# A change to a kernel

A Trainium2 kernel in raw Bass. Each change is traced through the code before it is run; then its result is given, and at the end why.

## The inputs

From the reference program:

~~~python
kernel_name = 'mk_flamingo_gated_d4_seqx_r4_87e1f9'
~~~

The reference program's inputs, by name, type and shape:

~~~text
x: float32 [2, 1024, 256]
ctx_1024: float32 [2, 77, 256]
mask_1x1xSxS2_ik0: int32 [1, 1, 1024, 77]
g_xattn: float32 [4]
g_ffn: float32 [4]
L0_xattn_Wq: float32 [256, 256]
L0_xattn_bq: float32 [256]
L0_xattn_Wk: float32 [256, 256]
L0_xattn_bk: float32 [256]
L0_xattn_Wv: float32 [256, 256]
L0_xattn_bv: float32 [256]
L0_xattn_Wo: float32 [256, 256]
L0_xattn_bo: float32 [256]
L0_ffn_gate_w: float32 [16, 256]
L0_ffn_Wg: float32 [16, 512, 256]
L0_ffn_Wu: float32 [16, 512, 256]
L0_ffn_Wd: float32 [16, 256, 512]
L0_ffn_Ws_g: float32 [512, 256]
L0_ffn_Ws_u: float32 [512, 256]
L0_ffn_Ws_d: float32 [256, 512]
L1_xattn_Wq: float32 [64, 256]
L1_xattn_bq: float32 [64]
L1_xattn_Wk: float32 [64, 256]
L1_xattn_bk: float32 [64]
L1_xattn_Wv: float32 [256, 256]
L1_xattn_bv: float32 [256]
L1_ffn_w1: float32 [1024, 256]
L1_ffn_conv_w: float32 [1024, 1, 3]
L1_ffn_conv_b: float32 [1024]
L1_ffn_w2: float32 [256, 1024]
L2_xattn_W: float32 [256, 256]
L2_xattn_b: float32 [256]
L2_ffn_w_up: float32 [1024, 256]
L2_ffn_w_down: float32 [256, 1024]
L3_xattn_w_q: float32 [256, 256]
L3_xattn_w_k: float32 [256, 256]
L3_xattn_w_v: float32 [256, 256]
L3_xattn_w_o: float32 [256, 256]
L3_ffn_wg: float32 [8, 256]
L3_ffn_w1: float32 [8, 512, 256]
L3_ffn_w3: float32 [8, 512, 256]
L3_ffn_w2: float32 [8, 256, 512]
~~~

## The kernel

This version passes the check below. Parts that the changes do not touch are left out, as marked.

~~~python
from contextlib import ExitStack
import numpy as np
import concourse.bass as bass
from concourse import mybir
F32 = mybir.dt.float32
F32R = mybir.dt.float32r
BF16 = mybir.dt.bfloat16
F16 = mybir.dt.float16
I32 = mybir.dt.int32
U32 = mybir.dt.uint32
ALU = mybir.AluOpType
ACT = mybir.ActivationFunctionType
AX = mybir.AxisListType
P = 128
B, S, D = 2, 1024, 256
NT = B * S // P
TB = S // P
# ... lines 18 to 21 left out
LN_EPS = 1e-5
# ... lines 23 to 25 left out
class Steps:
    def __init__(self, sem, base=0):
        self.sem, self.base, self.n = sem, base, 0
    def did(self, ins):
        self.n += 1
        return ins.then_inc(self.sem, 1)
    def last(self):
        return self.base + self.n
class Core:
    pass
def sbuf(nc, ctx, name, shape, dt=F32):
    _used[name] = _used.get(name, 0) + 1
    name = f"{name}_{_used[name]}"
    return ctx.enter_context(nc.sbuf_tensor(name, shape, dt))
def semaphores(nc, ctx, prefix, names):
    made = [ctx.enter_context(nc.semaphore(prefix + n)) for n in names.split()]
    _made.extend(made)
    return made
# ... lines 44 to 68 left out
    K.ps = ctx.enter_context(nc.psum_tensor("ps", [P, 8, 512], F32))
    K.x = sbuf(nc, ctx, "x_sb", [P, NT, D])
    K.xn = sbuf(nc, ctx, "xn_sb", [P, NT, D])
    K.ident = sbuf(nc, ctx, "ident", [P, P])
    K.identb = sbuf(nc, ctx, "identb", [P, P], BF16)
    K.zeros = sbuf(nc, ctx, "zeros", [P, D])
    K.ones = sbuf(nc, ctx, "ones", [P, P])
    K.head8 = sbuf(nc, ctx, "head8", [P, 8])
    K.headmask = sbuf(nc, ctx, "headmask", [P, 4])
    K.headpair = sbuf(nc, ctx, "headpair", [P, 2])
    K.own = sbuf(nc, ctx, "own", [P, CHUNKS * 3])
    K.powers = sbuf(nc, ctx, "powers", [P, 2, NT])
    K.npow, K.hpow = K.powers[:, 0, :], K.powers[:, 1, :]
    K.gate = sbuf(nc, ctx, "gates", [P, 2, 4])
    K.ctx_nat = sbuf(nc, ctx, "ctx_nat", [L, B, D])
    K.ctxT = sbuf(nc, ctx, "ctxT", [P, KT, B * L])
    K.st = sbuf(nc, ctx, "bn_st", [P, NT, 6])
    K.nv = sbuf(nc, ctx, "norm_vec", [P, 10, NT])
    K.x_in = semaphores(nc, ctx, "x_in", "0 1 2 3")
# ... lines 88 to 156 left out
class Weights:
    def __init__(self, nc, ctx, ins):
        self.nc, self.ctx, self.ins, self.loads = nc, ctx, ins, []
# ... lines 160 to 163 left out
    def rows(self, name):
        src = self.ins[name].rearrange("(k p) o -> p k o", p=P)
        return self.add(name, list(src.shape), src)
    def experts(self, name):
        src = self.ins[name].rearrange("e (k p) o -> p e k o", p=P)
# ... lines 169 to 176 left out
class Rows:
    def __init__(self, nc, ctx, K, tag, groups, made=None):
        self.K, self.groups = K, groups
        self.s_vec, self.s_pow, self.s_shift, self.by_dve, self.by_act = made or semaphores(
            nc, ctx, tag, "vec pow shift by_dve by_act")
    def moments(self, dve, g):
        nv, st = self.K.nv, self.K.st
        lo, hi = self.groups[g]
# ... lines 185 to 196 left out
    def root(self, pool, g):
        nv = self.K.nv
        lo, hi = self.groups[g]
        pool.wait_ge(self.s_vec, 7 * g + 7)
        pool.tensor_tensor(nv[:, 7, lo:hi], nv[:, 6, lo:hi], self.K.npow[:, lo:hi], ALU.pow).then_inc(self.s_pow, 1)
    def shift(self, dve, g):
        nv = self.K.nv
        lo, hi = self.groups[g]
# ... lines 205 to 207 left out
    def on_dve(self, dve, lo, hi):
        K, nv = self.K, self.K.nv
# ... lines 210 to 212 left out
    def on_act(self, act, lo, hi):
        K, nv = self.K, self.K.nv
# ... lines 215 to 217 left out
def multihead(nc, ctx, K, tag, layer, wq, wk, wv, wo, k_in, v_in, q_in, rest_in, bq=None, bk=None, bvc=None, bo=None,
# ... lines 219 to 227 left out
    ps = K.ps
    groups = [(4 * g, 4 * g + 4) for g in range(4)] if first else [(0, 4), (4, NT)]
    norm = Rows(nc, ctx, K, tag + "n_", groups)
    with ExitStack() as c:
# ... lines 232 to 261 left out
        with nc.Block(no_gpsimd_drain=True) as block:
# ... lines 263 to 421 left out
            def _(act):
# ... lines 423 to 426 left out
                def copy_queries(b, half, banks):
                    for ct in range(KT):
                        act.wait_ge(q_ps, 4 * b + 2 * half + ct + 1)
                        dst = qT[:, ct, half * 512:(half + 1) * 512]
# ... lines 431 to 605 left out
class AlignSide:
    GROUPS = [(0, TB), (TB, NT)]
    def __init__(self, K, wT, wn, bc, loaded, a, cr, eo, bcb, sems, row_sems):
        self.K, self.wT, self.wn, self.bc, self.loaded = K, wT, wn, bc, loaded
        self.a, self.cr, self.eo, self.bcb = a, cr, eo, bcb
        self.s_e, self.s_eb, self.s_bc, self.s_a, self.s_ab, self.stat, self.by_pool, self.s_tr, self.s_copied = sems
        self.norm = Rows(None, None, K, "", self.GROUPS, row_sems)
# ... lines 613 to 616 left out
        K, ps = self.K, self.K.ps
# ... lines 618 to 634 left out
        ps = self.K.ps
# ... lines 636 to 647 left out
    def rows_on_pool(self, pool, lo, hi):
        K, nv = self.K, self.K.nv
# ... lines 650 to 657 left out
        K = self.K
# ... lines 659 to 666 left out
        K = self.K
# ... lines 668 to 682 left out
class TernaryWeights:
    F = 1024
    FT = F // P
    def __init__(self, K, ins, raw, tu, wv, part, sems):
        self.K, self.tu, self.wv, self.part = K, tu, wv, part
# ... lines 688 to 690 left out
        for n, name in enumerate(("L2_ffn_w_up", "L2_ffn_w_down")):
            src = ins[name].rearrange("(k p) o -> p k o", p=P)
# ... lines 693 to 695 left out
        for dst, src in self.loads:
# ... lines 697 to 719 left out
def align_and_ternary(nc, ctx, K, tag, side, tw, layer, prefetch):
    F, FT, W = tw.F, tw.FT, 512
    NG = B * S // W
    ps = K.ps
    with ExitStack() as c:
        sm = sbuf(nc, c, tag + "sm", [P, NG, 4, L])
        pT = sbuf(nc, c, tag + "pT", [L, 2, W])
        table = sbuf(nc, c, tag + "table", [P, 2])
# ... lines 728 to 735 left out
        vec = sbuf(nc, c, tag + "vec", [P, NG, 5, 4])
# ... lines 737 to 756 left out
        with nc.Block(no_gpsimd_drain=True) as block:
# ... lines 758 to 1041 left out
            def _(pool):
# ... lines 1043 to 1046 left out
                def root(g):
                    pool.wait_ge(vstep, 3 * g + 1)
                    pool.tensor_tensor(vec[:, g, 1, :], vec[:, g, 0, :], K.hpow[:, 0:4], ALU.pow).then_inc(rms, 1)
                side.norm.root(pool, 1)
                pool.wait_ge(side.norm.s_pow, 2)
# ... lines 1052 to 1061 left out
            def _(dve):
                def front(g):
# ... lines 1064 to 1072 left out
                    dve.tensor_tensor(sm[:, g, :, :], sm[:, g, :, :], av[:, g, 0, :].unsqueeze(2).broadcast_to([P, 4, L]),
                                      ALU.subtract).then_inc(a_in, 1)
                fac = Steps(a_fac)
                def weigh(g):
# ... lines 1077 to 1080 left out
                    dve.wait_ge(a_fac, fac.last())
                    fac.did(dve.tensor_scalar(av[:, g, 3, :], av[:, g, 2, :], gate_a, None, ALU.mult))
                    dve.wait_ge(a_fac, fac.last())
                def attended(g, u):
# ... lines 1085 to 1093 left out
                    for t in (2 * n, 2 * n + 1):
                        dve.bn_stats(K.st[:, t, :], K.x[:, t, :]).then_inc(a_st, 1)
                def down_signs(i):
                    cols = slice(W * i, W * (i + 1))
                    if i:
                        dve.wait_ge(tw.s_set, tw.steps.last())
                    tw.signs(dve, 1, td, free, cols)
                def moments(g):
                    nv, st = K.nv, K.st
# ... lines 1103 to 1108 left out
                    dve.wait_ge(n_vec, v.last())
                    v.did(dve.tensor_scalar(nv[:, 3, t], nv[:, 0, t], 0.5, None, ALU.mult))
                    v.did(dve.tensor_tensor(nv[:, 4, t], nv[:, 1, t], nv[:, 1, t], ALU.mult))
                    dve.wait_ge(n_vec, v.last())
                    v.did(dve.scalar_tensor_tensor(nv[:, 5, t], nv[:, 4, t], D / 4.0, nv[:, 2, t], ALU.mult, ALU.add))
                    dve.wait_ge(n_vec, v.last())
                    v.did(dve.tensor_scalar(spread[:, 0, 0, t], nv[:, 5, t], 1.0 / D, LN_EPS, ALU.mult, ALU.add))
                    v.did(dve.tensor_scalar(spread[:, 0, 1, t], nv[:, 5, t], 1.0 / D, None, ALU.mult))
                def scale_rows(g):
                    nv = K.nv
# ... lines 1119 to 1122 left out
                    dve.wait_ge(n_scale, s.last())
                    s.did(dve.tensor_scalar(nv[:, 1, t], nv[:, 0, t], 1e-8, None, ALU.add))
                    dve.wait_ge(n_scale, s.last())
                    s.did(dve.reciprocal(nv[:, 2, t], nv[:, 1, t]))
                    dve.wait_ge(n_scale, s.last())
                    s.did(dve.tensor_tensor(spread[:, 1, 0, t], nv[:, 2, t], spread[:, 1, 0, t], ALU.mult))
                    dve.wait_ge(n_scale, s.last())
                    s.did(dve.scalar_tensor_tensor(spread[:, 1, 1, t], nv[:, 3, t], -1.0, spread[:, 1, 0, t], ALU.mult, ALU.mult))
                def low_part(u):
                    dve.wait_ge(x_hi, u + 1)
                    hi = xh[:, :, 2 * u * P:(2 * u + 2) * P]
                    dve.tensor_tensor(xl[:, :, 2 * u * P:(2 * u + 2) * P],
                                      ps[:, 6 + u % 2, :].rearrange("p (k c) -> p k c", k=KT), hi.bitcast(F32),
                                      ALU.subtract).then_inc(x_lo, 1)
                def split(g, f):
                    n = g * FT + f
                    dve.wait_ge(h_sb, n + 1)
# ... lines 1140 to 1146 left out
                    dve.tensor_tensor(hl[g % 2][:, f, :], h[:, n % 4, :], hh[g % 2][:, f, :].bitcast(F32),
                                      ALU.subtract).then_inc(h_lo, 1)
# ... lines 1149 to 1154 left out
                def root(g):
                    dve.wait_ge(q_ps, g + 1)
                    dve.tensor_scalar(vec[:, g, 0, :], ps[:, 3, 4 * g:4 * g + 4], 1.0 / F, None, ALU.mult).then_inc(vstep, 1)
# ... lines 1158 to 1175 left out
                dve.wait_ge(side.stat, NT)
# ... lines 1177 to 1297 left out
class GateAhead:
    GROUPS = [(0, 4), (4, 8), (8, 12), (12, 14), (14, 16)]
    LOGITS = 4
    def __init__(self, nc, ctx, K, tag, E, gw, gw_in, xn_dram):
        self.K, self.E, self.gw, self.gw_in, self.xn_dram = K, E, gw, gw_in, xn_dram
        self.norm = Rows(nc, ctx, K, tag + "n_", self.GROUPS)
        self.lgT = sbuf(nc, ctx, tag + "lgT", [96, 512])
        self.n_out = 4 * 16
        self.stat, self.tr, self.turned, self.lg_ps, self.lg_sb, self.l_ps, self.rows_out = semaphores(
            nc, ctx, tag, "stat tr turned lg_ps lg_sb l_ps rows_out")
    def sync(self, sp, x_done):
        K = self.K
# ... lines 1310 to 1319 stand in the diff
    def vector(self, dve, n):
        for g, (lo, hi) in enumerate(self.GROUPS[:4]):
            if n == hi:
                dve.wait_ge(self.stat, hi)
                self.norm.moments(dve, g)
            if n in (hi + 1, hi + 2) and hi - lo == 4:
                dve.wait_ge(self.norm.s_pow, g + 1)
                self.norm.on_dve(dve, lo + 2 * (n - hi - 1), lo + 2 * (n - hi))
            if n == hi + 1 and hi - lo == 2:
                dve.wait_ge(self.norm.s_pow, g + 1)
                self.norm.on_dve(dve, lo, hi)
    def vector_end(self, dve):
        lo, hi = self.GROUPS[4]
        dve.wait_ge(self.stat, hi)
        self.norm.moments(dve, 4)
        dve.wait_ge(self.norm.s_pow, 5)
        self.norm.on_dve(dve, lo, hi)
# ... lines 1337 to 1340 left out
    def tensor(self, pe, n, s_used):
        if n in self.TURNS:
            u = self.TURNS[n]
            pe.wait_ge(self.norm.by_dve, 2 * u + 2)
# ... lines 1345 to 1351 left out
            m.then_inc(self.tr, 1)
    def tensor_end(self, pe):
        K, ps = self.K, self.K.ps
        def last_rows(u):
            pe.wait_ge(self.norm.by_dve, 2 * u + 2)
            for t in (2 * u, 2 * u + 1):
                for k in range(KT):
                    m = pe.transpose(ps[:, u - 4, (2 * k + t % 2) * P:(2 * k + t % 2 + 1) * P],
                                     K.xn[:, t, k * P:(k + 1) * P], K.ident[:, :])
            m.then_inc(self.tr, 1)
        def last_logits(u):
            pe.wait_ge(self.turned, u + 1)
            for t in (2 * u, 2 * u + 1):
                for k in range(KT):
                    m = pe.matmul(ps[:, self.LOGITS, (t - 12) * P + 96:(t - 12) * P + 96 + self.E], K.xnT[:, k, t * P:(t + 1) * P],
                                  self.gw[:, k, 0:self.E], start=(k == 0), stop=(k == KT - 1), skip_group_check=True)
            return m
        pe.wait_ge(*self.gw_in)
        pe.wait_ge(self.turned, 6)
        for k in range(KT):
            for q in range(3):
# ... lines 1373 to 1382 stand in the diff
    def scalar(self, act, n):
        K = self.K
        if n in self.TURNS:
            u = self.TURNS[n]
            act.wait_ge(self.tr, u + 1)
# ... lines 1388 to 1390 left out
    def scalar_end(self, act):
        K = self.K
        def copy_rows(u):
            act.wait_ge(self.tr, u + 1)
# ... lines 1395 to 1397 left out
        act.activation(self.lgT[:, :], K.ps[0:96, 0, :], ACT.Copy).then_inc(self.lg_sb, 1)
        copy_rows(6)
        copy_rows(7)
class RouteAhead(GateAhead):
    def __init__(self, nc, ctx, K, tag, E, gw, gw_in, xn_dram, out_rows):
# ... lines 1403 to 1405 left out
        self.NTILE = (2 * B * S + E * (P - 1)) // P
        NTILE = self.NTILE
# ... lines 1408 to 1410 left out
        self.jrow = sbuf(nc, ctx, tag + "jrow", [P, NTILE])
        self.lane_i = sbuf(nc, ctx, tag + "lane_i", [P, P], I32)
        self.tok_i = sbuf(nc, ctx, tag + "tok_i", [P, NT], I32)
        self.tok = sbuf(nc, ctx, tag + "tok", [P, NT])
        self.dump_i = sbuf(nc, ctx, tag + "dump_i", [P, 1], I32)
        self.dump = sbuf(nc, ctx, tag + "dump", [P, 1])
        self.tri = sbuf(nc, ctx, tag + "tri", [P, P])
        self.trib = sbuf(nc, ctx, tag + "trib", [P, P], BF16)
# ... lines 1419 to 1425 stand in the diff
    def rows_of_x(self, sp, x_done, q, rows, tiles):
        sp.wait_ge(x_done, 4 * q + 4)
        sp.dma_start(self.out_rows[rows, :].rearrange("(t p) d -> p t d", p=P), self.K.x[:, tiles, :]).then_inc(self.rows_out, 16)
    def gpsimd(self, pool):
        pool.iota(self.rev_i[:, :], [[-1, 8]], base=8, channel_multiplier=0).then_inc(self.table, 1)
        pool.iota(self.jrow_i[:, :], [[1, self.NTILE]], base=0, channel_multiplier=0).then_inc(self.table, 1)
        pool.iota(self.lane_i[:, :], [[1, P]], base=0, channel_multiplier=0).then_inc(self.table, 1)
        pool.iota(self.tok_i[:, :], [[P, NT]], base=1, channel_multiplier=1).then_inc(self.table, 1)
        pool.iota(self.dump_i[:, :], [[1, 1]], base=B * S + 1, channel_multiplier=1).then_inc(self.table, 1)
        pool.affine_select(out=self.tri[:, :], in_=self.K.ones[:, :], compare_op=ALU.is_ge, fill=0.0, base=-1,
                           pattern=[[1, P]], channel_multiplier=-1).then_inc(self.table, 1)
        pool.memset(self.ev[:, :, :], 0.0).then_inc(self.table, 1)
# ... lines 1438 to 1443 stand in the diff
                     (self.trib, self.tri),
                     (self.onesb, self.K.ones)):
            dve.tensor_copy(f[:, :], i[:, :]).then_inc(self.table_f, 1)
    def vector(self, dve, n):
        if n == 2:
            self.tables(dve)
        super().vector(dve, n)
class SigmoidAttention:
    GROUPS = [(0, 4), (4, 8), (8, 12), (12, 14), (14, 16)]
    QK = 64
    def __init__(self, nc, ctx, K, tag, layer, wqn, wk, wv, bq, bk, bv, loaded, spare):
        self.K, self.wqn, self.wk, self.wv, self.bq, self.bk, self.bv, self.loaded = K, wqn, wk, wv, bq, bk, bv, loaded
        self.norm = Rows(nc, ctx, K, tag + "n_", self.GROUPS)
# ... lines 1457 to 1461 left out
        (self.s_k, self.s_kb, self.s_v, self.s_vb, self.s_a, self.s_ab, self.stat, self.tr, self.turned, self.s_ps, self.s_z,
         self.s_y, self.s_x) = semaphores(nc, ctx, tag, "k kb v vb a ab stat tr turned s_ps z y x")
        self.gate = K.gate[:, 0, layer:layer + 1]
    def keys_tensor(self, pe):
        K, ps, QK = self.K, self.K.ps, self.QK
# ... lines 1467 to 1483 left out
        ps, QK = self.K.ps, self.QK
# ... lines 1485 to 1493 left out
    def turn_rows(self, pe, u, *free):
        K = self.K
# ... lines 1496 to 1502 left out
        m.then_inc(self.tr, 1)
    def copy_rows(self, act, u):
        K = self.K
        act.wait_ge(self.tr, u + 1)
# ... lines 1507 to 1509 left out
        K, b = self.K, g * 512 // S
# ... lines 1511 to 1533 left out
    def residual(self, dve, n, stat):
        K = self.K
# ... lines 1536 to 1539 left out
        for t in (2 * n, 2 * n + 1):
            dve.bn_stats(K.st[:, t, :], K.x[:, t, :]).then_inc(stat, 1)
class BitFfn:
    GROUPS = [(0, 4), (4, 8), (8, 12), (12, 16)]
# ... lines 1544 to 1547 left out
    def __init__(self, nc, ctx, K, tag, layer, ins, wneg, xd, act_s, side, tw, free):
        self.K, self.wneg, self.xd, self.act_s = K, wneg, xd, act_s
        self.side, self.tw, self.free = side, tw, free
        F, FT = self.F, self.FT
        self.norm = Rows(nc, ctx, K, tag + "n_", self.GROUPS)
# ... lines 1553 to 1556 left out
        for n, name in enumerate(("L1_ffn_w1", "L1_ffn_w2")):
            src = ins[name].rearrange("(k p) o -> p k o", p=P)
# ... lines 1559 to 1571 left out
        self.vec = sbuf(nc, ctx, tag + "vec", [P, 3, NT])
# ... lines 1573 to 1577 left out
        (self.loaded, self.s_part, self.s_set, self.s_const, self.s_sum, self.stat, self.s_amax, self.s_max, self.s_xm, self.s_deq,
         self.x_ps, self.xh_sb, self.xl_sb, self.h_ps, self.y0, self.tap, self.y_sb, self.a_sb, self.t_ps, self.t_step,
         self.sc_ready, self.qf_sb, self.u_ps, self.u_sb, self.y_ps, self.x_done) = semaphores(
# ... lines 1581 to 1592 left out
    def sync(self, sp):
        for dst, src in self.loads:
            sp.dma_start(dst, src).then_inc(self.loaded, 16)
# ... lines 1596 to 1630 left out
    def moments(self, dve, g):
        dve.wait_ge(self.stat, self.GROUPS[g][1])
# ... lines 1633 to 1636 left out
    def largest(self, dve, g):
        lo, hi = self.GROUPS[g]
# ... lines 1639 to 1641 left out
        dve.wait_ge(self.s_amax, s.last())
        s.did(dve.tensor_scalar(a[:, 1, :], a[:, 0, :], 1e-5, 1.0 / 127, ALU.max, ALU.mult))
        dve.wait_ge(self.s_amax, s.last())
        dve.reciprocal(a[:, 2, :], a[:, 1, :]).then_inc(self.s_max, 1)
    def quantise(self, act, g):
        act.wait_ge(self.s_max, g + 1)
        for t in range(*self.GROUPS[g]):
            act.activation(self.xd[:, t, :], self.K.xn[:, t, :], ACT.Identity, bias=self.magic[:, 0:1],
                           scale=self.vec[:, 2, t:t + 1]).then_inc(self.s_xm, 1)
# ... lines 1651 to 1670 left out
    def low_part(self, dve, u):
        dve.wait_ge(self.xh_sb, u + 1)
        cols = slice(u % 4 * 2 * P, (u % 4 * 2 + 2) * P)
        hi = self.xh[u // 4][:, :, cols]
        dve.tensor_tensor(self.xl[u // 4][:, :, cols],
                          self.K.ps[:, self.bank(u), :].rearrange("p (k c) -> p k c", k=KT), hi.bitcast(F32),
                          ALU.subtract).then_inc(self.xl_sb, 1)
# ... lines 1678 to 1699 left out
    def taps(self, dve, n):
# ... lines 1701 to 1706 left out
        dve.scalar_tensor_tensor(y[:, 0:S - 1], h[:, 1:S], self.cws[:, f, 2:3], y[:, 0:S - 1], ALU.mult,
                                 ALU.add).then_inc(self.y_sb, 1)
    def silu(self, act, n):
        act.wait_ge(self.y_sb, n + 1)
# ... lines 1711 to 1737 left out
    def scale(self, dve, b, i):
# ... lines 1739 to 1742 left out
        dve.wait_ge(self.t_step, t.last())
# ... lines 1744 to 1747 left out
    def scaled(self, act, b, i):
# ... lines 1749 to 1764 left out
        K, n = self.K, b * TB + i
# ... lines 1766 to 1796 left out
def expert_choice_ffn(nc, ctx, K, tag, ahead, buf, layer, acc_dram, nxt, make_bit, make_side, next_weights, old, cleared):
    E, F = 16, 512
    CAP = S * 2 // E
    FT = F // P
    NS, FIRST = B * S // 256, 6
    W = 2 * P
    ps = K.ps
# ... lines 1804 to 1806 left out
    with ExitStack() as c:
        lg = sbuf(nc, c, tag + "lg", [P, NT, E])
        sc = sbuf(nc, c, tag + "sc", [P, TB, B, E])
        vec = sbuf(nc, c, tag + "vec", [P, 3, NT])
# ... lines 1811 to 1839 left out
        with nc.Block(no_gpsimd_drain=True) as block:
            @block.sync
            def _(sp):
# ... lines 1843 to 1854 left out
                with sp.Fori(1, E // 2) as pair:
                    e = 2 * pair
                    for p in range(2):
# ... lines 1858 to 1861 left out
                        dst, src, sem = buf.down_load(e + p, p)
# ... lines 1863 to 1956 left out
            def _(pe):
# ... lines 1958 to 1998 left out
                def tokens(p):
                    return [xgT[p][:, k, :] for k in range(KT)]
# ... lines 2001 to 2029 left out
                last = E // 2 - 1
# ... lines 2031 to 2282 left out
            def _(dve):
                dve.sem_inc(h_sb, 2)
                for p in range(2):
                    dve.sem_inc(out_dma[p], 32)
                s = Steps(smx)
                def then(ins):
                    s.did(ins)
                    dve.wait_ge(smx, s.last())
                dve.wait_ge(ahead.l_ps, 1)
                logits = ps[:, ahead.LOGITS, :].rearrange("p (i c e) -> p c i e", i=4, c=4)[:, :, :, 0:E]
                best = vec[:, 0, :].rearrange("p (c i) -> p c i", c=4)
                then(dve.tensor_reduce(best, logits, AX.X, ALU.max))
                dve.tensor_tensor(lg[:, :, :].rearrange("p (c i) e -> p c i e", c=4), logits,
                                  best.unsqueeze(3).broadcast_to([P, 4, 4, E]), ALU.subtract).then_inc(exp_in, 1)
# ... lines 2297 to 2304 left out
                def pick(step):
                    r, part = step // 3, step % 3
                    best = tw[:, 8 * r:8 * r + 8]
# ... lines 2308 to 2310 left out
                    elif part == 1:
                        dve.max_index(ti[:, 8 * r:8 * r + 8], best, left).then_inc(rnd, 1)
                    else:
                        then(dve.match_replace(va[1 - r % 2][:, :], best, left, -1.0))
                        if r == 0:
                            dve.sem_inc(rnd, 1)
                def hidden(n, p):
# ... lines 2318 to 2320 left out
                    dve.tensor_tensor(hT[p][:, :, :].rearrange("p a c -> p (a c)"), ge[p][:, :],
                                      ps[:, 2:4, :].rearrange("p a c -> p (a c)"), ALU.mult).then_inc(h_sb, 1)
                step = 0
# ... lines 2324 to 2340 left out
                def weighed(e, p):
                    dve.wait_ge(y_ps, e + p + FIRST + 3)
# ... lines 2343 to 2346 left out
                    m.then_inc(y_sb, 1)
                for e in range(0, E, 2):
# ... lines 2349 to 2352 left out
                    if e == 0:
                        for p in range(2):
                            dve.wait_ge(out_dma[p], 32 + 32 * FIRST // 2)
# ... lines 2356 to 2368 left out
                def moments(q):
                    dve.wait_ge(acc_in[q], 16)
                    for t in range(4 * q, 4 * q + 4):
                        dve.bn_stats(K.st[:, t, :], K.x[:, t, :]).then_inc(nxt.stat, 1)
                    dve.wait_ge(nxt.stat, 4 * q + 4)
                    nxt.norm.moments(dve, q)
                def complete_shared(p):
# ... lines 2376 to 2380 left out
                    for t in (12 + 2 * p, 13 + 2 * p):
                        dve.bn_stats(K.st[:, t, :], K.x[:, t, :]).then_inc(nxt.stat, 1)
                    dve.wait_ge(nxt.stat, 14 + 2 * p)
# ... lines 2384 to 2482 left out
                bit.signs(dve, 2)
                bit.signs(dve, 3)
                bit.residual(dve, 1, 5)
                bit.residual(dve, 1, 6)
                bit.residual(dve, 1, 7)
# ... lines 2488 to 2493 stand in the diff
    xn_dram, out_rows = ahead.xn_dram, ahead.out_rows
    gate = K.gate[:, 1, layer:layer + 1]
    with ExitStack() as r:
        take = sbuf(nc, r, tag + "take", [P, NTILE], U32)
        give = sbuf(nc, r, tag + "give", [P, NTILE], U32)
        weight = sbuf(nc, r, tag + "weight", [P, NTILE])
        te = sbuf(nc, r, tag + "te", [1, NTILE], I32)
        oh = sbuf(nc, r, tag + "oh", [P, TOP, NT, E])
        both = sbuf(nc, r, tag + "both", [P, NT, E], BF16)
        tmp = sbuf(nc, r, tag + "tmp", [P, 2, NT, E])
        at = sbuf(nc, r, tag + "at", [P, TOP, NT, E])
        vec = sbuf(nc, r, tag + "vec", [P, 8, NT])
        slf = sbuf(nc, r, tag + "slf", [P, TOP, NT])
        hi = sbuf(nc, r, tag + "hi", [P, TOP, NT])
        lo = sbuf(nc, r, tag + "lo", [P, TOP, NT], F16)
        gwt = sbuf(nc, r, tag + "gwt", [P, 3, TOP, NT])
        part = sbuf(nc, r, tag + "part", [P, 3, TOP, NT], BF16)
# ... lines 2511 to 2516 stand in the diff
        cmp = sbuf(nc, r, tag + "cmp", [1, NTILE, E])
        cnt = sbuf(nc, r, tag + "cnt", [1, NTILE])
        room = K.room[:, :, :].rearrange("p a c -> p (a c)")
        s1, hid = ([room[:, (2 * n + i) * F:(2 * n + i + 1) * F] for i in range(2)] for n in range(2))
        xs, xsT = ([room[:, 6 * F + (2 * n + i) * D:6 * F + (2 * n + i + 1) * D] for i in range(2)] for n in range(2))
# ... lines 2522 to 2530 stand in the diff
        TOTAL, RANK, SLOT, WEIGHT = 4, 5, 6, 5
        assert NTILE % 2
        with nc.Block(no_gpsimd_drain=True) as block:
            @block.sync
            def _(sp):
                for dst, src in w2_loads:
                    sp.dma_start(dst, src).then_inc(w2_in, 16)
# ... lines 2538 to 2540 left out
            def _(pool):
                def gather(j):
                    pool.indirect_dma_start(xs[j % 2][:, :], None, xn_dram[:, :],
                                            bass.IndirectOffsetOnAxis(ap=take[:, j:j + 1], axis=0)).then_inc(x_in[j % 2], 16)
                pool.sem_inc(yo_free, 2)
                pool.wait_ge(ahead.rows_out, ahead.n_out)
                pool.wait_ge(take_rdy, 1)
                gather(0)
                gather(1)
# ... lines 2550 to 2555 stand in the diff
                        pool.wait_ge(xt_ps, j + 3)
                        gather(j + 4)
                    pool.wait_ge(y_sb, j + 3)
                    if j:
                        pool.wait_ge(y_out[(j - 1) % 2], 16 * ((j - 1) // 2 + 1))
                        pool.sem_inc(yo_free, 1)
                    pool.indirect_dma_start(out_rows[:, :], bass.IndirectOffsetOnAxis(ap=give[:, j:j + 1], axis=0),
# ... lines 2563 to 2566 left out
            def _(pe):
                def keep_busy(n):
                    for _ in range(n):
                        pe.matmul(ps[:, UP1[0], :], K.ident[:, :], K.x[:, 0:2, :].rearrange("p t d -> p (t d)"),
                                  start=True, stop=True)
                pe.sem_inc(y_ps, 2)
                keep_busy(2)
# ... lines 2574 to 2593 stand in the diff
                        m = pe.transpose(ps[:, X_BANK, n * P:(n + 1) * P], xs[p][:, n * P:(n + 1) * P], K.ident[:, :])
                    m.then_inc(xt_ps, 1)
                def expert_of(j):
                    where = te[0:1, j:j + 1] if isinstance(j, int) else te[0:1, bass.ds(j, 1)]
                    return pe.value_load(where, min_val=0, max_val=E - 1)
# ... lines 2599 to 2605 left out
                def down(j, p, e):
                    pe.wait_ge(h_sb, j + 3)
                    pe.wait_ge(y_sb, j + 2)
# ... lines 2609 to 2612 left out
                def slot_weights():
                    pe.wait_ge(w_rdy, 1)
# ... lines 2615 to 2619 left out
                    m.then_inc(w_ps, 1)
                def tile(j, p, before, there, between=None, early=False):
                    pe.wait_ge(xt_sb, j + 1)
# ... lines 2623 to 2628 left out
                    pe.wait_ge(h_sb, j + 1)
                    up(j, p, 1, UP3, up_ps)
                    if there is not None:
                        pe.wait_ge(xt_sb, j + 2)
# ... lines 2633 to 2636 left out
                pe.wait_ge(te_rdy, 1)
                pe.wait_ge(xt_sb, 1)
                pe.wait_ge(silu, 1)
                up(0, 0, 0, UP1, h1_ps)
                turn(1, 16)
                pe.wait_ge(h_sb, 1)
# ... lines 2643 to 2648 stand in the diff
                with pe.Fori(1, (NTILE - 3) // 2) as k:
                    tile(2 * k + 1, 1, True, 16 * k + 32)
                    tile(2 * k + 2, 0, True, 16 * k + 48)
                tile(NTILE - 2, 1, True, None)
                tile(NTILE - 1, 0, False, None, early=True)
                down(NTILE - 1, 0, expert_of(NTILE - 1))
            @block.scalar
            def _(act):
                act.wait_ge(far, 1)
                act.activation(vec[:, 3, :], vec[:, 2, :], ACT.Exp).then_inc(ratio, 1)
# ... lines 2659 to 2664 left out
                def gated(j, p):
                    act.wait_ge(h1_ps, j + 1)
                    act.wait_ge(h_sb, j + 1)
# ... lines 2668 to 2674 left out
                act.sem_inc(silu, 2)
                act.wait_ge(ahead.rows_out, ahead.n_out)
                act.wait_ge(K.experts_in, 16 * n_up)
                act.wait_ge(te_rdy, 1)
# ... lines 2679 to 2689 left out
            def _(dve):
                s = Steps(step)
                def then(ins):
                    s.did(ins)
                    dve.wait_ge(step, s.last())
                def wide(v):
                    return v.unsqueeze(2).broadcast_to([P, NT, E])
                def per_expert(v):
                    return v.unsqueeze(1).broadcast_to([P, NT, E])
                dve.wait_ge(ahead.table_f, 6)
                dve.wait_ge(ahead.l_ps, 1)
                logits = ps[:, ahead.LOGITS, :].rearrange("p (i c e) -> p c i e", i=4, c=4)[:, :, :, 0:E]
                split = tmp[:, 0, :, :].rearrange("p (c i) e -> p c i e", c=4)
                s.did(dve.tensor_copy(split, logits))
                best, next_best = vec[:, 0, :], vec[:, 1, :]
                then(dve.tensor_reduce(best.rearrange("p (c i) -> p c i", c=4), logits, AX.X, ALU.max))
                src = tmp[:, 0, :, :]
                for n, top in enumerate((best, next_best)):
                    if n:
                        then(dve.tensor_reduce(top, src, AX.X, ALU.max))
                    then(dve.tensor_tensor(at[:, 0, :, :], src, wide(top), ALU.is_equal))
                    then(dve.tensor_tensor(at[:, 1, :, :], at[:, 0, :, :], per_expert(ahead.rev[:, :]), ALU.mult))
                    then(dve.tensor_reduce(vec[:, 4, :], at[:, 1, :, :], AX.X, ALU.max))
                    then(dve.tensor_tensor(oh[:, n, :, :], at[:, 1, :, :], wide(vec[:, 4, :]), ALU.is_equal))
                    if n == 0:
# ... lines 2715 to 2730 stand in the diff
                                       tmp[:, 0, :, :].unsqueeze(1).broadcast_to([P, TOP, NT, E]), ALU.mult))
                then(dve.tensor_reduce(slf[:, :, :], at[:, :, :, :], AX.X, ALU.add))
                then(dve.tensor_scalar(hi[:, :, :], slf[:, :, :], 1.0 / P, (P - 1.0) / (2 * P), ALU.mult, ALU.subtract))
                then(dve.tensor_scalar(hi[:, :, :], hi[:, :, :], MAGIC, MAGIC, ALU.add, ALU.subtract))
# ... lines 2735 to 2745 stand in the diff
                                      ahead.lanes[:, :, :], ALU.is_equal).then_inc(cells, 1)
                then(dve.tensor_tensor(cmp[:, :, :], ev[0:1, 2, 1:E + 1].unsqueeze(1).broadcast_to([1, NTILE, E]),
                                       ahead.jrow[0:1, :].unsqueeze(2).broadcast_to([1, NTILE, E]), ALU.is_le))
                then(dve.tensor_reduce(cnt[:, :], cmp[:, :, :], AX.X, ALU.add))
# ... lines 2750 to 2756 stand in the diff
                    if a < 2:
                        then(dve.tensor_tensor(gwt[:, a + 1, :, :], gwt[:, a, :, :], part[:, a, :, :], ALU.subtract))
# ... lines 2759 to 2769 stand in the diff
                    dve.wait_ge(y_ps, j + 1)
                    dve.tensor_tensor(hid[p][:, :], s1[p][:, :], ps[:, UP3[p], :], ALU.mult).then_inc(h_sb, 1)
                def give_back(j, p):
                    dve.wait_ge(y_ps, j + 3)
                    dve.wait_ge(yo_free, j + 1)
                    of_tile = weight[:, j:j + 1] if isinstance(j, int) else weight[:, bass.ds(j, 1)]
# ... lines 2776 to 2783 stand in the diff
                    hidden(j, p)
                    if more:
                        copy_turned(j + 2, p)
                    if before:
                        give_back(j - 1, 1 - p)
                tile(0, 0, False, True)
                dve.wait_ge(w_ps, 1)
                then(dve.tensor_copy(wsum[:, :], ps[:, WEIGHT, 0:NTILE]))
                then(dve.tensor_tensor(wsum[:, :], wsum[:, :], ps[:, WEIGHT, NTILE:2 * NTILE], ALU.add))
                then(dve.tensor_tensor(weight[:, :], wsum[:, :], ps[:, WEIGHT, 2 * NTILE:3 * NTILE], ALU.add))
# ... lines 2794 to 2800 left out
def flamingo(nc, ins, out):
    K = Core()
    with ExitStack() as ctx:
        constants(nc, ctx, K)
        K.row_gathered = lasting_semaphores(nc, ctx, "row_gathered", "0 1")
        K.row_scattered = lasting_semaphores(nc, ctx, "row_scattered", "0 1")
        K.rows_taken = lasting_semaphores(nc, ctx, "rows_taken", "0 1")
        K.rows_given = lasting_semaphores(nc, ctx, "rows_given", "0 1")
        (early_in, cleared) = lasting_semaphores(nc, ctx, "early_", "in cleared")
        K.room = sbuf(nc, ctx, "room", [P, 4, 1024])
# ... lines 2811 to 2818 left out
        with ExitStack() as front:
# ... lines 2820 to 2827 left out
            (gate1_in,) = semaphores(nc, front, "w1_", "gate")
# ... lines 2829 to 2832 left out
            with ExitStack() as sub:
                k_in, v_in, q_in, rest_in = semaphores(nc, sub, "w0_", "k v q rest")
# ... lines 2835 to 2868 left out
        gate_in, K.experts_in = semaphores(nc, ctx, "experts_", "gate in")
        xn_dram = nc.dram_tensor("xn_rows_7", (B * S, D), F32, kind="Internal").ap()
        ahead = RouteAhead(nc, ctx, K, "g7_", 8, gw, (gate_in, 16), xn_dram, out)
# ... lines 2872 to 2923 left out
~~~

## The check

Each version is built for the chip and then run in the instruction-level simulator with its race detector on. The run must end, and the outputs must be finite and agree with the reference within bounds. A version can fail by a data race, a semaphore race, a deadlock, NaN or inf, wrong values, a read of memory that it has not written, or a refusal by the build. The simulator fills memory that was never written with NaN and refuses most reads of bytes that still belong to an earlier tile.

## Change 1, to the kernel above

~~~diff
--- before.py
+++ after.py
@@ -1310,10 +1310,12 @@
         for q in range(4):
             rows, tiles = slice(q * 512, (q + 1) * 512), slice(4 * q, 4 * q + 4)
             self.rows_of_x(sp, x_done, q, rows, tiles)
-            sp.wait_ge(self.norm.by_dve, 4 * q + 4)
+            self.rows_made(sp, q)
             sp.dma_start(self.xn_dram[rows, :].rearrange("(t p) d -> p t d", p=P), K.xn[:, tiles, :]).then_inc(self.rows_out, 16)
     def rows_of_x(self, sp, x_done, q, rows, tiles):
         pass
+    def rows_made(self, sp, q):
+        sp.wait_ge(self.norm.by_dve, 4 * q + 4)
     def gpsimd(self, pool):
         for g in range(len(self.GROUPS)):
             self.norm.root(pool, g)
@@ -1373,10 +1375,14 @@
                 m = pe.matmul(ps[32 * q:32 * q + 32, 0, :], self.gw[:, k, :], K.xnT[:, k, q * 512:(q + 1) * 512],
                               start=(k == 0), stop=(k == KT - 1), skip_group_check=True)
         m.then_inc(self.lg_ps, 1)
+        def turn_logits():
+            pe.wait_ge(self.lg_sb, 1)
+            for i in range(4):
+                pe.transpose(ps[:, self.LOGITS, i * P:i * P + 96], self.lgT[:, i * P:(i + 1) * P], K.ident[0:96, 0:96])
+        self.tensor_last(pe, last_rows, turn_logits, last_logits)
+    def tensor_last(self, pe, last_rows, turn_logits, last_logits):
         last_rows(6)
-        pe.wait_ge(self.lg_sb, 1)
-        for i in range(4):
-            pe.transpose(ps[:, self.LOGITS, i * P:i * P + 96], self.lgT[:, i * P:(i + 1) * P], K.ident[0:96, 0:96])
+        turn_logits()
         last_logits(6)
         last_rows(7)
         last_logits(7).then_inc(self.l_ps, 1)
@@ -1419,7 +1425,7 @@
         self.onesb = sbuf(nc, ctx, tag + "onesb", [P, P], BF16)
         self.ev = sbuf(nc, ctx, tag + "ev", [P, 3, E + 1])
         self.lanes = sbuf(nc, ctx, tag + "lanes", [P, P, NT], F16)
-        self.table, self.table_f, self.wide_f = semaphores(nc, ctx, tag, "table table_f wide_f")
+        self.table, self.table_f, self.wide_f, self.scaled = semaphores(nc, ctx, tag, "table table_f wide_f scaled")
     def sync(self, sp, x_done):
         sp.dma_start(self.out_rows[B * S:B * S + P, :], self.K.zeros[:, :]).then_inc(self.rows_out, 16)
         super().sync(sp, x_done)
@@ -1438,6 +1444,42 @@
         pool.wait_ge(self.table, 7)
         pool.tensor_copy(self.lanes[:, :, :], self.lane_i[:, :].unsqueeze(2).broadcast_to([P, P, NT])).then_inc(self.wide_f, 1)
         super().gpsimd(pool)
+    def rows_made(self, sp, q):
+        if q < 3:
+            sp.wait_ge(self.norm.by_dve, 4 * q + 4)
+        else:
+            sp.wait_ge(self.scaled, 2)
+    def vector_end(self, dve):
+        nv, st, norm = self.K.nv, self.K.st, self.norm
+        lo, hi = self.GROUPS[4]
+        t = slice(lo, hi)
+        v = Steps(norm.s_vec, 28)
+        dve.wait_ge(self.stat, hi)
+        v.did(dve.tensor_tensor(nv[:, 0, t], st[:, t, 1], st[:, t, 4], ALU.add))
+        dve.wait_ge(norm.s_vec, v.last())
+        v.did(dve.tensor_scalar(nv[:, 3, t], nv[:, 0, t], 0.5, None, ALU.mult))
+        dve.wait_ge(norm.s_vec, v.last())
+        for i in range(lo, hi):
+            dve.tensor_scalar(self.K.xn[:, i, :], self.K.x[:, i, :], nv[:, 3, i:i + 1], None, ALU.subtract).then_inc(norm.by_dve, 1)
+        v.did(dve.tensor_tensor(nv[:, 1, t], st[:, t, 1], st[:, t, 4], ALU.subtract))
+        v.did(dve.tensor_tensor(nv[:, 2, t], st[:, t, 2], st[:, t, 5], ALU.add))
+        dve.wait_ge(norm.s_vec, v.last())
+        v.did(dve.tensor_tensor(nv[:, 4, t], nv[:, 1, t], nv[:, 1, t], ALU.mult))
+        dve.wait_ge(norm.s_vec, v.last())
+        v.did(dve.scalar_tensor_tensor(nv[:, 5, t], nv[:, 4, t], D / 4.0, nv[:, 2, t], ALU.mult, ALU.add))
+        dve.wait_ge(norm.s_vec, v.last())
+        v.did(dve.tensor_scalar(nv[:, 6, t], nv[:, 5, t], 1.0 / D, LN_EPS, ALU.mult, ALU.add))
+        dve.wait_ge(norm.s_pow, 5)
+        dve.wait_ge(self.tr, 8)
+        dve.wait_ge(norm.by_dve, hi)
+        for i in range(lo, hi):
+            dve.tensor_scalar(self.K.xn[:, i, :], self.K.xn[:, i, :], nv[:, 7, i:i + 1], None, ALU.mult).then_inc(self.scaled, 1)
+    def tensor_last(self, pe, last_rows, turn_logits, last_logits):
+        last_rows(6)
+        last_rows(7)
+        turn_logits()
+        last_logits(6)
+        last_logits(7).then_inc(self.l_ps, 1)
     def tables(self, dve):
         dve.wait_ge(self.table, 7)
         for f, i in ((self.rev, self.rev_i), (self.jrow, self.jrow_i), (self.tok, self.tok_i), (self.dump, self.dump_i),
@@ -2488,6 +2530,7 @@
     return side
 def top2_ffn(nc, ctx, K, tag, ahead, layer, w1, w3, w2, n_up, w2_loads):
     E, F, TOP = 8, 512, 2
+    FIRST = 4
     FT = F // P
     ps = K.ps
     NTILE = ahead.NTILE
@@ -2511,6 +2554,8 @@
         in_lane = sbuf(nc, r, tag + "in_lane", [P, TOP, P, NT], F16)
         in_tile = sbuf(nc, r, tag + "in_tile", [P, TOP, NT, NTILE], F16)
         hot = sbuf(nc, r, tag + "hot", [P, TOP, NT, NTILE], BF16)
+        hot_first = sbuf(nc, r, tag + "hot_first", [P, TOP, NT, FIRST], BF16)
+        in_first = sbuf(nc, r, tag + "in_first", [P, TOP, NT, FIRST], F16)
         in_w = sbuf(nc, r, tag + "in_w", [P, TOP, NT, 3, NTILE], BF16)
         empty = sbuf(nc, r, tag + "empty", [P, NTILE])
         wsum = sbuf(nc, r, tag + "wsum", [P, NTILE])
@@ -2522,9 +2567,9 @@
         yo = [sbuf(nc, r, tag + f"yo{i}", [P, D]) for i in range(2)]
         wb = [K.xn[:, 8 * i:8 * i + 8, :].rearrange("p t d -> p (t d)").rearrange("p (n k f) -> p n k f", n=2, k=KT)
               for i in range(2)]
-        (step, far, ratio, oh_rdy, rank_ps, cells, slot_ps, take_rdy, give_rdy, w_rdy, w_ps, te_rdy, xt_ps, xt_sb, h1_ps,
+        (step, far, ratio, oh_rdy, total_ps, rank_ps, cells, tiles, slot_ps, take_rdy, give_rdy, w_rdy, w_ps, te_rdy, xt_ps, xt_sb, h1_ps,
          up_ps, silu, h_sb, w_sb, y_ps, y_sb, w2_in, yo_free) = semaphores(
-            nc, r, tag, "step far ratio oh_rdy rank_ps cells slot_ps take_rdy give_rdy w_rdy w_ps te_rdy xt_ps xt_sb "
+            nc, r, tag, "step far ratio oh_rdy total_ps rank_ps cells tiles slot_ps take_rdy give_rdy w_rdy w_ps te_rdy xt_ps xt_sb "
             "h1_ps up_ps silu h_sb w_sb y_ps y_sb w2_in yo_free")
         x_in, y_out = K.rows_taken, K.rows_given
         UP1, UP3, Y_BANK, X_BANK = (0, 1), (2, 3), 6, 7
@@ -2550,6 +2595,7 @@
                 for j in range(2):
                     pool.wait_ge(xt_ps, j + 1)
                     gather(j + 2)
+                pool.wait_ge(take_rdy, 2)
                 pool.wait_ge(give_rdy, 1)
                 for j in range(NTILE):
                     if j + 4 < NTILE:
@@ -2574,20 +2620,28 @@
                 pe.wait_ge(oh_rdy, 1)
                 flat = both[:, :, :].rearrange("p t e -> p (t e)")
                 for n in range(NT):
-                    pe.matmul(ps[:, TOTAL, 0:E], ahead.onesb[:, :], both[:, n, :], start=(n == 0), stop=(n == NT - 1))
+                    m = pe.matmul(ps[:, TOTAL, 0:E], ahead.onesb[:, :], both[:, n, :], start=(n == 0), stop=(n == NT - 1))
+                m.then_inc(total_ps, 1)
                 pe.matmul(ps[:, RANK, 0:NT * E], ahead.trib[:, :], flat, start=True, stop=False, skip_group_check=True)
                 for n in range(1, NT):
                     m = pe.matmul(ps[:, RANK, n * E:NT * E], ahead.onesb[:, :], flat[:, 0:(NT - n) * E], start=False,
                                   stop=(n == NT - 1), skip_group_check=True)
                 m.then_inc(rank_ps, 1)
-                keep_busy(5)
+                keep_busy(4)
                 for n in range(TOP):
+                    pe.wait_ge(cells, n + 1)
                     for t in range(NT):
-                        pe.wait_ge(cells, n + 1)
-                        m = pe.matmul(ps[:, SLOT, 0:NTILE], in_lane[:, n, :, t], in_tile[:, n, t, :],
+                        m = pe.matmul(ps[:, SLOT, 0:FIRST], in_lane[:, n, :, t], in_first[:, n, t, :],
                                       start=(n == 0 and t == 0), stop=(n == TOP - 1 and t == NT - 1))
                 m.then_inc(slot_ps, 1)
                 keep_busy(3)
+                def all_slots():
+                    pe.wait_ge(tiles, 1)
+                    for n in range(TOP):
+                        for t in range(NT):
+                            m = pe.matmul(ps[:, SLOT, 0:NTILE], in_lane[:, n, :, t], in_tile[:, n, t, :],
+                                          start=(n == 0 and t == 0), stop=(n == TOP - 1 and t == NT - 1))
+                    m.then_inc(slot_ps, 1)
                 def turn(p, there):
                     pe.wait_ge(x_in[p], there)
                     for n in range(KT):
@@ -2643,6 +2697,7 @@
                 up(0, 0, 1, UP3, up_ps)
                 pe.wait_ge(xt_sb, 2)
                 turn(0, 32)
+                all_slots()
                 pe.wait_ge(w2_in, 16 * len(w2_loads))
                 tile(1, 1, True, 32, slot_weights)
                 tile(2, 0, True, 48)
@@ -2715,16 +2770,19 @@
                         then(dve.scalar_tensor_tensor(tmp[:, 1, :, :], oh[:, 0, :, :], -3e38, src, ALU.mult, ALU.add))
                         src = tmp[:, 1, :, :]
                 dve.tensor_tensor(both[:, :, :], oh[:, 0, :, :], oh[:, 1, :, :], ALU.add).then_inc(oh_rdy, 1)
-                dve.tensor_tensor(vec[:, 2, :], next_best, best, ALU.subtract).then_inc(far, 1)
+                then(dve.tensor_tensor(vec[:, 2, :], next_best, best, ALU.subtract))
+                lo14, hi16 = ahead.GROUPS[4]
+                dve.tensor_tensor(vec[:, 2, lo14:hi16], vec[:, 2, lo14:hi16], ahead.K.nv[:, 7, lo14:hi16], ALU.mult).then_inc(far, 1)
                 dve.wait_ge(ratio, 1)
                 then(dve.tensor_scalar(vec[:, 5, :], vec[:, 3, :], 1.0, None, ALU.add))
                 then(dve.reciprocal(vec[:, 6, :], vec[:, 5, :]))
                 then(dve.tensor_scalar(gwt[:, 0, 0, :], vec[:, 6, :], gate, None, ALU.mult))
-                dve.wait_ge(rank_ps, 1)
+                dve.wait_ge(total_ps, 1)
                 ev = ahead.ev
                 then(dve.tensor_scalar(ev[:, 0, 1:E + 1], ps[:, TOTAL, 0:E], 1.0 / P, (P - 1.0) / (2 * P), ALU.mult, ALU.add))
                 then(dve.tensor_scalar(ev[:, 1, 1:E + 1], ev[:, 0, 1:E + 1], MAGIC, MAGIC, ALU.add, ALU.subtract))
                 then(dve.tensor_tensor_scan(ev[:, 2, :], K.ones[:, 0:E + 1], ev[:, 1, :], 0.0, ALU.mult, ALU.add))
+                dve.wait_ge(rank_ps, 1)
                 then(dve.scalar_tensor_tensor(tmp[:, 0, :, :], per_expert(ev[:, 2, 0:E]), float(P),
                                               ps[:, RANK, 0:NT * E].rearrange("p (t e) -> p t e", t=NT), ALU.mult, ALU.add))
                 then(dve.tensor_tensor(at[:, :, :, :], oh[:, :, :, :],
@@ -2735,11 +2793,14 @@
                 then(dve.scalar_tensor_tensor(lo[:, :, :], hi[:, :, :], -float(P), slf[:, :, :], ALU.mult, ALU.add))
                 def cells_of(v, n):
                     return v.unsqueeze(3).broadcast_to([P, TOP, NT, n])
-                then(dve.tensor_tensor(hot[:, :, :, :], cells_of(hi[:, :, :], NTILE),
-                                       ahead.jrow[:, :].unsqueeze(1).unsqueeze(1).broadcast_to([P, TOP, NT, NTILE]),
-                                       ALU.is_equal))
-                s.did(dve.tensor_tensor(in_tile[:, :, :, :], hot[:, :, :, :],
-                                        ahead.tok[:, :].unsqueeze(1).unsqueeze(3).broadcast_to([P, TOP, NT, NTILE]), ALU.mult))
+                def one_hot(dst, n):
+                    return dve.tensor_tensor(dst[:, :, :, :], cells_of(hi[:, :, :], n),
+                                             ahead.jrow[:, 0:n].unsqueeze(1).unsqueeze(1).broadcast_to([P, TOP, NT, n]), ALU.is_equal)
+                def tokens(dst, src, n):
+                    return dve.tensor_tensor(dst[:, :, :, :], src[:, :, :, :],
+                                             ahead.tok[:, :].unsqueeze(1).unsqueeze(3).broadcast_to([P, TOP, NT, n]), ALU.mult)
+                then(one_hot(hot_first, FIRST))
+                s.did(tokens(in_first, hot_first, FIRST))
                 dve.wait_ge(ahead.wide_f, 1)
                 for n in range(TOP):
                     dve.tensor_tensor(in_lane[:, n, :, :], lo[:, n, :].unsqueeze(1).broadcast_to([P, P, NT]),
@@ -2750,7 +2811,10 @@
                 dve.tensor_scalar(te[:, :], cnt[:, :], E - 1.0, None, ALU.min).then_inc(te_rdy, 1)
                 dve.wait_ge(slot_ps, 1)
                 of_slot = ps[:, SLOT, 0:NTILE]
-                dve.tensor_scalar(take[:, :], of_slot, -1.0, 0.0, ALU.add, ALU.max).then_inc(take_rdy, 1)
+                dve.tensor_scalar(take[:, 0:FIRST], of_slot[:, 0:FIRST], -1.0, 0.0, ALU.add, ALU.max).then_inc(take_rdy, 1)
+                dve.wait_ge(take_rdy, 1)
+                then(one_hot(hot, NTILE))
+                tokens(in_tile, hot, NTILE).then_inc(tiles, 1)
                 then(dve.tensor_tensor(gwt[:, 0, 1, :], gwt[:, 0, 0, :], vec[:, 3, :], ALU.mult))
                 for a in range(3):
                     then(dve.tensor_copy(part[:, a, :, :], gwt[:, a, :, :]))
@@ -2759,11 +2823,15 @@
                 def weigh(a):
                     return dve.tensor_tensor(in_w[:, :, :, a, :], hot[:, :, :, :], cells_of(part[:, a, :, :], NTILE), ALU.mult)
                 weigh(0)
-                then(dve.tensor_scalar(empty[:, :], of_slot, 0.0, ahead.dump[:, 0:1], ALU.is_equal, ALU.mult))
-                dve.scalar_tensor_tensor(give[:, :], of_slot, -1.0, empty[:, :], ALU.add, ALU.add).then_inc(give_rdy, 1)
                 def copy_turned(j, p):
                     dve.wait_ge(xt_ps, j + 1)
                     dve.tensor_copy(xsT[p][:, :], ps[:, X_BANK, 0:D]).then_inc(xt_sb, 1)
+                copy_turned(0, 0)
+                copy_turned(1, 1)
+                dve.wait_ge(slot_ps, 2)
+                dve.tensor_scalar(take[:, FIRST:], of_slot[:, FIRST:], -1.0, 0.0, ALU.add, ALU.max).then_inc(take_rdy, 1)
+                then(dve.tensor_scalar(empty[:, :], of_slot, 0.0, ahead.dump[:, 0:1], ALU.is_equal, ALU.mult))
+                dve.scalar_tensor_tensor(give[:, :], of_slot, -1.0, empty[:, :], ALU.add, ALU.add).then_inc(give_rdy, 1)
                 def hidden(j, p):
                     dve.wait_ge(silu, j + 3)
                     dve.wait_ge(up_ps, j + 1)
@@ -2776,8 +2844,6 @@
                     dve.tensor_scalar(yo[p][:, :], ps[:, Y_BANK, 0:D], of_tile, None, ALU.mult).then_inc(y_sb, 1)
                 dve.sem_inc(h_sb, 2)
                 dve.sem_inc(y_sb, 2)
-                copy_turned(0, 0)
-                copy_turned(1, 1)
                 weigh(1)
                 weigh(2).then_inc(w_rdy, 1)
                 def tile(j, p, before, more):
~~~

### Trace

1. The hunks, in the diff's order.
 - `GateAhead.sync` calls a new `rows_made`, with the same wait as before.
 - `tensor_end` delegates its tail to `tensor_last`; the base order is unchanged.
 - `RouteAhead` gains the semaphore `scaled`, plus overrides of `rows_made`, `vector_end` and `tensor_last`. These touch `nv` rows 0 to 7, `xn` tiles 12 to 15, and PSUM banks 2, 3 and 4.
 - `top2_ffn` gains `FIRST = 4`, `hot_first`, `in_first`, `total_ps` and `tiles`.
 - Pool gains `pool.wait_ge(take_rdy, 2)`.
 - PE splits TOTAL from RANK, makes four slot columns first, and adds `all_slots()` after `turn(0, 32)`.
 - DVE scales two columns of `vec[:, 2]`, waits on TOTAL and RANK separately, and writes `take` in two parts. It moves `copy_turned(0, 0)`, `copy_turned(1, 1)` and the `give` computation.

2. Does the rewritten `vector_end` count correctly on `s_vec`? The base is 28. The increments are nv0 29, nv3 30, nv1 31, nv2 32, nv4 33, nv5 34 and nv6 35. Pool's `root(4)` waits for 7*4+7 = 35. Each value is waited for before its reader: nv0 at 29, nv3 at 30, nv1 and nv2 at 32, nv4 at 33, nv5 at 34. The VectorE page warns that a same-engine read after a write needs a semaphore, and every such pair here has one.

3. Does `xn` get rescaled while PE still reads it? Centred tiles 14 and 15 bring `by_dve` to 16, and `last_rows(7)` waits for 2*7+2 = 16. Its last transpose makes `tr` 8. DVE waits `s_pow` 5, `tr` 8 and `by_dve` 16 before the in-place multiply. SP waits `scaled` 2 before it stores tiles 12 to 15, and that point on DVE lies after `by_dve` 16. The accesses are ordered.

4. Can the new order in `tensor_last` block or clash? `last_rows(6)` writes bank 2, `last_rows(7)` bank 3, and `turn_logits` bank 4. ACT's `scalar_end` copies `lgT`, then rows 6, then rows 7, and needs only `lg_ps`, `tr` 7 and `tr` 8. PE produces all of these without waiting on anything later. `last_logits(6)` still waits `turned` 7 and `last_logits(7)` waits 8. Bank 3's earlier users lie partly in omitted lines. `by_dve` 16 follows `stat` 16 on DVE, so the residual work precedes it.

5. Are the logits of centred but unscaled rows handled? Positive scaling per row leaves the top two unchanged. In `last_logits`, tile t sits at `(t - 12) * P + 96`, so i = t-12 and c = 3, which puts it at column 12+i of `vec`. Columns 14 and 15 are therefore the unscaled ones, and `vec[:, 2, 14:16]` is multiplied by `nv[:, 7, 14:16]`, after a `then` and before `far`. DVE has already waited for `s_pow` 5. The values agree.

6. TOTAL and RANK: `total_ps` is raised by the last TOTAL matmul. DVE then reads bank 4 while PE writes bank 5. The PSUM page's collision rule is per bank and quadrant, so different banks are clean. DVE waits `rank_ps` before reading bank 5.

7. First slots: `in_first` is written before the `cells` increments, on the same queue as the instructions that raise `cells`. PE waits for 1, then 2, and writes columns 0 to 3 of bank 6. DVE reads only `of_slot[:, 0:FIRST]`, so no unwritten column is read. Gathers 0 to 3 use `take` columns 0 to 3, and gather 4 follows `take_rdy` 2. The two new tiles are 2*16*4*2 = 256 bytes per partition each.

8. Reuse of bank 6 by `all_slots`: DVE waits `take_rdy` 1, then writes `hot` and `in_tile`, and raises `tiles`. PE waits for `tiles`, so the first read is finished before the second group starts. `down(0)` waits `h_sb` 3, which arrives with `hidden(0)`, behind the `give` reads. The data side is in order.

9. Can PE reach `all_slots()`? Its printed order after the first slots is:
 - `pe.wait_ge(te_rdy, 1)`, `pe.wait_ge(xt_sb, 1)`, `pe.wait_ge(silu, 1)`
 - `up(0, 0, 0, UP1, h1_ps)`, `turn(1, 16)`
 - `pe.wait_ge(h_sb, 1)`
 - `up(0, 0, 1, UP3, up_ps)`, `pe.wait_ge(xt_sb, 2)`, `turn(0, 32)`, `all_slots()`

 So `h_sb` must be at least 1 before the second `slot_ps` increment.

10. Who raises `h_sb`? In `top2_ffn` the printed sources are both on DVE: `dve.sem_inc(h_sb, 2)` and the tail of `hidden`, `.then_inc(h_sb, 1)`, which in the printed lines is called only from `tile`. After the change DVE's order is:
 - `copy_turned(0, 0)`, `copy_turned(1, 1)`
 - `dve.wait_ge(slot_ps, 2)`
 - the rest of `take`, then `empty` and `give`
 - `dve.sem_inc(h_sb, 2)`, `dve.sem_inc(y_sb, 2)`
 - `weigh(1)`, `weigh(2)`, `tile(0, 0, False, True)`

 In the version before, `sem_inc(h_sb, 2)` stood ahead of both `copy_turned` calls and no second slot wait existed.

11. Run with values. After the first slots `slot_ps` is 1 and `h_sb` is 0. DVE copies turned tile 0, so `xt_sb` is 1. PE issues the first up-projection and `turn(1, 16)`, so `xt_ps` reaches 2. DVE copies tile 1, so `xt_sb` is 2, and DVE then stops at `slot_ps >= 2` with the value 1. PE stands at `h_sb >= 1` with the value 0. `slot_ps` gets its second increment only from `all_slots`, behind PE's wait. `h_sb` gets its first only behind DVE's wait.

12. Could another engine break the cycle? ACT's `gated` itself waits `h_sb` at j+1 and raises nothing shown on it. Pool stops at `take_rdy` 2, which DVE raises only after `slot_ps` 2. Both engines run their streams in order, so neither can skip its wait.

13. Weighing: the normalisation change, the bank reuse and the split `take` all close on printed waits. The cycle between PE's `h_sb` wait and DVE's `slot_ps` wait holds on every schedule and precedes any output. The forecast is a run that stops in the last block with PE and DVE waiting on each other.

Verdict before the run: it deadlocks (chance of passing: 3 in 100).

### Result

The version deadlocked.

~~~text
DeadlockException: Deadlock detected!
simulate(): machine quiescent with 9 timeline(s) still parked — deadlock:
  Core 0: DVE waits for PE, PE waits for DVE.
  The program has branches, so an instruction said to be still to come may never run.
  Core 0: DVE is stuck at I-10309 (TensorScalarPtr, kernel.py:2832): f7_slot_ps (Sem180) is 1 and must be >= 2. PE I-9579 (Matmult, kernel.py:2642) would add 1, but comes 43 instructions after I-9534, where PE is stuck.
  Core 0: PE is stuck at I-9534 (EventSemaphore, just before kernel.py:2657): f7_h_sb (Sem123) is 0 and must be >= 1. DVE I-10313 (EventSemaphore, just before kernel.py:2824) would add 2, but comes 3 instructions after I-10309, where DVE is stuck; 5 more instructions would add to it.
  Core 0: PL is stuck at I-9062 (EventSemaphore, just before kernel.py:2588): f7_take_rdy (Sem179) is 1 and must be >= 2. DVE I-10309 (TensorScalarPtr, kernel.py:2832) would add 1, but DVE is stuck at it.
  Core 0: SP is stuck at I-10408 (EventSemaphore): barrier_Pool_Activation_PE_DVE_SP_release (Sem97) is 0 and must be >= 1. PL I-10410 (EventSemaphore) would add 4, but comes 190 instructions after I-9062, where PL is stuck.
  Core 0: ACT is stuck at I-10129 (Activation, kernel.py:2723): f7_h_sb (Sem123) is 0 and must be >= 1. DVE I-10313 (Event
~~~

## Trying a fix

Step 11 found this fault: DVE's `f7_slot_ps` is 1 of 2 at I-10309, PE's `f7_h_sb` 0 of 1 at I-9534. Each increment stands behind the other's wait. The starting credits belong ahead of DVE's slot wait, as in the version before.

~~~diff
--- before.py
+++ after.py
@@ -2827,4 +2827,6 @@
                     dve.wait_ge(xt_ps, j + 1)
                     dve.tensor_copy(xsT[p][:, :], ps[:, X_BANK, 0:D]).then_inc(xt_sb, 1)
+                dve.sem_inc(h_sb, 2)
+                dve.sem_inc(y_sb, 2)
                 copy_turned(0, 0)
                 copy_turned(1, 1)
@@ -2843,6 +2845,4 @@
                     of_tile = weight[:, j:j + 1] if isinstance(j, int) else weight[:, bass.ds(j, 1)]
                     dve.tensor_scalar(yo[p][:, :], ps[:, Y_BANK, 0:D], of_tile, None, ALU.mult).then_inc(y_sb, 1)
-                dve.sem_inc(h_sb, 2)
-                dve.sem_inc(y_sb, 2)
                 weigh(1)
                 weigh(2).then_inc(w_rdy, 1)
~~~

With `h_sb` at 2, PE passes its wait, finishes `turn(0, 32)` and reaches `all_slots`, whose `tiles` wait DVE has already met. `slot_ps` then becomes 2. `down(0)` still needs `h_sb` 3 from `hidden(0)`, behind the `give` reads of bank 6, so the early credits expose nothing there. No totals change. The remaining risk is a wrong value or race that the deadlock hid, likely small. Chance of passing: 85 in 100.

The patched version passed the check.

The run confirms that moving the two increments cures the deadlock and that no second fault showed; the patched version was not run on a chip. The patch adds no wait and gives up nothing of the change. Directly before `dve.wait_ge(slot_ps, 2)` should also do, since the failing run passed both `copy_turned` calls without the credits; that was not run. "As in the version before" is false: there the credits followed the sole slot wait, `dve.wait_ge(slot_ps, 1)`, and preceded both `copy_turned` calls.

## Why change 1 failed

The rule comes from the code and the message: a wait can end only if enough of its suppliers to reach its count can run without passing that same wait. Before the change no second slot wait existed, and PE made all the slot columns before its first wait on `h_sb`. A chip would likely hang too, since the Trainium skill's page on debugging hangs lists unsatisfiable semaphore waits as a cause; not run.

The trace in hindsight. The forecast was right. Steps 9 to 11 decided it, and step 12's Pool and ACT waits also match the message. A clause of step 13 is false: it has the cycle precede any output, but `rows_of_x` stores tiles of `K.x` to `out_rows`, for which the call passes `out`, and Pool had already passed its wait on `rows_out`. Of the printed stores to `out_rows`, only the scattered results lie behind the cycle.

Step 4 rested on left-out lines for ACT's wait on `lg_ps`, the `turned` increments and bank 3's earlier users. Step 7 leaned on queue order for `in_first` ahead of `cells`, with no wait on that write printed between them. So step 13's "all close on printed waits" goes too far. The failing run got past both points but stopped before the outputs were compared; the patched version's pass bears on their order and values in the simulator only.

To carry over. When a wait is inserted ahead of increments, priming ones such as `sem_inc(h_sb, 2)` included, follow its producers back through their engines' earlier waits, and through the engines that supply those waits, and check that enough of the producers can run without any increment that now stands behind the wait.
